# A change to a kernel

A Trainium2 kernel in raw Bass. Each change is traced through the code before it is run; then its result is given, and at the end why.

## The inputs

From the reference program:

~~~python
kernel_name = 'mk_adaln_d1_jaxref_r8_361d2b'
_drawn_inputs = setup_inputs
def setup_inputs(seed: int=0):
    np.random.seed(seed)
    _w = jnp.asarray
    def _L0_attn_setup():
        import jax, jax.numpy as jnp
        import numpy as np
        import math
        B, T, E = (2, 256, 256)
        G, QPG, D = (4, 4, 128)
        def sinusoidal_pe(t, d, dtype):
            pos = jnp.arange(t, dtype=jnp.float32)[:, None]
            i = jnp.arange(0, d, 2, dtype=jnp.float32)
            inv_freq = jnp.exp(-(jnp.log(10000.0) * i / d))
            ang = pos * inv_freq
            pe = jnp.zeros((t, d), dtype=jnp.float32)
            pe = pe.at[:, 0::2].set(jnp.sin(ang)).at[:, 1::2].set(jnp.cos(ang))
            return pe.astype(dtype)
        key = jax.random.key(seed)
        ks = jax.random.split(key, 6)
        s = lambda fan_in: 1.0 / math.sqrt(fan_in)
        return {'x': jax.random.normal(ks[0], (B, T, E), dtype=jnp.float32), 'wq': jax.random.uniform(ks[1], (E, G * QPG * D), jnp.float32, -s(E), s(E)), 'bq': jax.random.uniform(ks[2], (G * QPG * D,), jnp.float32, -s(E), s(E)), 'wkv': jax.random.uniform(ks[3], (E, 2 * G * D), jnp.float32, -s(E), s(E)), 'bkv': jax.random.uniform(ks[4], (2 * G * D,), jnp.float32, -s(E), s(E)), 'wo': jax.random.uniform(ks[5], (G * QPG * D, E), jnp.float32, -s(G * QPG * D), s(G * QPG * D))}
    _L0_attn_in = _L0_attn_setup()
    def _L0_ffn_setup():
        import jax, jax.numpy as jnp
        import numpy as np
        NUM_EXPERTS_PER_TOK = 2
        key = jax.random.key(seed)
        k1, k2, k3, k4 = jax.random.split(key, 4)
        B, S, D, O, E = (4, 256, 256, 256, 8)
        x = jax.random.normal(k1, (B, S, D), dtype=jnp.float32)
        gate_w = jax.random.normal(k2, (E, D), dtype=jnp.float32) * (1.0 / np.sqrt(D))
        expert_w = jax.random.normal(k3, (E, O, D), dtype=jnp.float32) * (1.0 / np.sqrt(D))
        expert_b = jax.random.normal(k4, (E, O), dtype=jnp.float32) * 0.01
        return {'x': x, 'gate_w': gate_w, 'expert_w': expert_w, 'expert_b': expert_b}
    _L0_ffn_in = _L0_ffn_setup()
    _L0_c = _w((lambda *s: np.random.randn(*s).astype(np.float32) * 0.05)(2, 256))
    _L0_wmod = _w((lambda *s: np.random.randn(*s).astype(np.float32) * 0.05)(256, 6 * 256) * 256 ** (-0.5))
    _d = {'L0_attn_x': _L0_attn_in['x'], 'L0_attn_wq': _L0_attn_in['wq'], 'L0_attn_bq': _L0_attn_in['bq'], 'L0_attn_wkv': _L0_attn_in['wkv'], 'L0_attn_bkv': _L0_attn_in['bkv'], 'L0_attn_wo': _L0_attn_in['wo'], 'L0_ffn_gate_w': _L0_ffn_in['gate_w'], 'L0_ffn_expert_w': _L0_ffn_in['expert_w'], 'L0_ffn_expert_b': _L0_ffn_in['expert_b'], 'L0_c': _L0_c, 'L0_wmod': _L0_wmod}
    _x0 = _d['L0_attn_x']
    _d['L0_attn_x'] = jax.random.normal(jax.random.fold_in(jax.random.key(seed), 1), (2, 1024, 256), dtype=_x0.dtype)
    del _x0
    return _d
def setup_inputs(seed=0):
    import zlib
    import numpy as np
    out = dict(_drawn_inputs(seed))
    spreads = {}
    factors = {'L0_attn_wq': 6.173,
     'L0_attn_bq': 8.0,
     'L0_attn_wkv': 3.393,
     'L0_attn_bkv': 5.693,
     'L0_attn_wo': 3.031,
     'L0_ffn_expert_b': 38.134}
    for name, (base, spread) in spreads.items():
        noise = np.random.default_rng([zlib.crc32(name.encode()), seed]).standard_normal(out[name].shape)
        drawn = base * np.exp(spread * noise) if base else spread * noise
        out[name] = jnp.asarray(drawn.astype(out[name].dtype))
    for name, factor in factors.items():
        out[name] = (out[name] * factor).astype(out[name].dtype)
    return out
~~~

## The kernel

This version passes the check below. Parts that the changes do not touch are left out, as marked.

~~~python
from contextlib import ExitStack
import numpy as np
import concourse.bass as bass
from concourse import mybir
F32 = mybir.dt.float32
F32R = mybir.dt.float32r
U32 = mybir.dt.uint32
ALU = mybir.AluOpType
ACT = mybir.ActivationFunctionType
AXIS_X = mybir.AxisListType.X
P = 128
B, T, E = 2, 1024, 256
G, QPG, D = 4, 4, 128
HEADS = G * QPG
KE = E // P
NT = T // P
CH = 512
NC = T // CH
TPC = CH // P
EXPERTS, O = 8, 256
EPS = 1e-5
SCALE = float(1.0 / np.sqrt(np.float32(D)))
MASKED = -3.0e38
FREE = 2
MIX = [0, 2, 1, 3, 4, 5, 6, 7]
BANK_READ = [max(MIX.index(2 * i), MIX.index(2 * i + 1)) + 1 for i in range(EXPERTS // 2)]
SA, CA, GA, SB, CB, GB = range(6)
STEPS = [(c, j) for c in range(NC) for j in range((c + 1) * TPC)]
NS = len(STEPS)
PT = 3
# ... lines 31 to 37 stand in the diff
PIECES = []
for _i in range(NT):
    _w = (_i + 1) * P
    if _w <= CH:
        PIECES.append((_i, 0, max(_w, 2 * P), True))
    else:
        _a = CH if _w - CH >= 2 * P else _w - 2 * P
        PIECES += [(_i, 0, _a, False), (_i, _a, _w - _a, True)]
assert len(PIECES) == NS
FIRST_PIECE = [next(q for q in range(NS) if PIECES[q][0] == i) for i in range(NT)]
def score_offset(i):
    w = (i + 1) * P
    return CH - PIECES[FIRST_PIECE[i]][2] if w > CH else 0
# ... lines 51 to 63 left out
def adaln_block(nc, x, wq, bq, wkv, bkv, wo, gate_w, expert_w, expert_b, c_in, wmod, out):
    ctx = ExitStack()
    with ctx:
        def sem(name):
            return ctx.enter_context(nc.semaphore(name))
# ... lines 69 to 83 left out
        k_hi = sb("k_hi", [P, G, T], F32R)
        k_lo = sb("k_lo", [P, G, T], F32R)
        v_hi = sb("v_hi", [P, NT, G, D], F32R)
# ... lines 87 to 91 left out
        pt_hi = sb("pt_hi", [P, PT, CH], F32R)
        pt_lo = sb("pt_lo", [P, PT, CH], F32R)
# ... lines 94 to 96 left out
        q_hi, q_lo = zip(*[(sb(f"q_hi{i}", [P, T], F32R), sb(f"q_lo{i}", [P, T], F32R)) for i in range(2)])
        raw = sb("raw", [P, 2, CH])
        o_at = here()
        o_hi, o_lo = zip(*[(sb(f"o_hi{c}", [P, CH], F32R), sb(f"o_lo{c}", [P, CH], F32R)) for c in range(NC)])
        wq_raw = sb("wq_raw", [P, KE, D])
        wq_at = here()
        wq_hi = [sb(f"wq_hi{i}", [P, KE, D], F32R) for i in range(2)]
        wq_lo = [sb(f"wq_lo{i}", [P, KE, D], F32R) for i in range(2)]
        wo_raw = sb("wo_raw", [P, E])
        wo_hi = [sb(f"wo_hi{i}", [P, E], F32R) for i in range(2)]
        wo_lo = [sb(f"wo_lo{i}", [P, E], F32R) for i in range(2)]
        pos = sb("pos", [P, T])
        v_bias = sb("v_bias", [P, CH])
# ... lines 110 to 130 left out
        vb_row = at("vb_row", [1, CH], F32, v_at + 20480)
        ones_row = at("ones_row", [1, P], F32, v_at + 22528)
        sig_tmp = at("sig_tmp", [P, 3, KE * B], F32, v_at + 23552)
        h1_raw = at("h1_raw", [P, 2, CH], F32, o_at + 4096)
# ... lines 135 to 182 left out
        ps_t = ctx.enter_context(nc.psum_tensor("ps_t", [P, 2, CH], F32))
        ps_o = ctx.enter_context(nc.psum_tensor("ps_o", [P, CH], F32))
        ps_m = ctx.enter_context(nc.psum_tensor("ps_m", [P, CH], F32))
        def kv_bank(u):
            return ps_s[:, (u % 4) // 2, (u % 2) * CH:(u % 2 + 1) * CH]
        def raw_of(u):
            return raw[:, u % 2, :]
        x_in = [sem(f"x_in{i}") for i in range(NC + B - 1)]
        c_in_set, small_in, pos_in, wkv_in = sem("c_in_set"), sem("small_in"), sem("pos_in"), sem("wkv_in")
        wmod_in = [sem(f"wmod_in{i}") for i in range(2)]
        c_t, agg_step, xn1_set = sem("c_t"), sem("agg_step"), sem("xn1_set")
        const_set, pool_step, dve_step = sem("const_set"), sem("pool_step"), sem("dve_step")
        rows_t, rows_used, sig_exp, silu_set = sem("rows_t"), sem("rows_used"), sem("sig_exp"), sem("silu_set")
        modt_mm, modt_set, vb_mm, vb_set = sem("modt_mm"), sem("modt_set"), sem("vb_mm"), sem("vb_set")
        var_set, rstd_set, xn_set = sem("var_set"), sem("rstd_set"), sem("xn_set")
        ht_mm, ht_raw, ht_hi, ht_lo = [[sem(f"{name}{b}") for b in range(B)]
                                       for name in ("ht_mm", "ht_raw", "ht_hi", "ht_lo")]
        wkv_hi_set, wkv_lo_set = sem("wkv_hi_set"), sem("wkv_lo_set")
        kv_mm, kv_raw, kv_hi, k_cut, v_cut = sem("kv_mm"), sem("kv_raw"), sem("kv_hi"), sem("k_cut"), sem("v_cut")
        shift_set = sem("shift_set")
        acc_zero = sem("acc_zero")
        wq_in, wo_in = sem("wq_in"), sem("wo_in")
        wq_cut, wo_cut, w_step = sem("wq_cut"), sem("wo_cut"), sem("w_step")
        q_mm, q_raw, q_hi_set, q_lo_set = sem("q_mm"), sem("q_raw"), sem("q_hi_set"), sem("q_lo_set")
        masked = sem("masked")
        s_mm, max_set, exp_set = sem("s_mm"), sem("max_set"), sem("exp_set")
        t_mm, pt_hi_set, pt_lo_set, pv_mm = sem("t_mm"), sem("pt_hi_set"), sem("pt_lo_set"), sem("pv_mm")
        o_hi_set, o_lo_set = sem("o_hi_set"), sem("o_lo_set")
        rsum_set, y_mm, y_add = sem("rsum_set"), sem("y_mm"), sem("y_add")
        we_in, gmod_in = sem("we_in"), sem("gmod_in")
        gmod_step = sem("gmod_step")
        we_t, we_hi_set, we_lo_set = sem("we_t"), sem("we_hi_set"), sem("we_lo_set")
        silu_b_set, gmod_mm, gmod_set = sem("silu_b_set"), sem("gmod_mm"), sem("gmod_set")
        x_again_in = [sem(f"x_again_in{b}") for b in range(B)]
        xga_set, x1_set, ln_step, ve2_set, rs2_set = (sem("xga_set"), sem("x1_set"), sem("ln_step"),
                                                      sem("ve2_set"), sem("rs2_set"))
        xn2_set, h2_t, h2_set, h2_hi_set, h2_lo_set = (
            sem("xn2_set"), sem("h2_t"), sem("h2_set"), sem("h2_hi_set"), sem("h2_lo_set"))
        gate_mm, logits_set, gate_step, gap_set, egap_set = (
            sem("gate_mm"), sem("logits_set"), sem("gate_step"), sem("gap_set"), sem("egap_set"))
        coef_set, coef_mm, coef_t_set, yb_mm, yb_set = (
            sem("coef_set"), sem("coef_mm"), sem("coef_t_set"), sem("yb_mm"), sem("yb_set"))
        moe_mm, mixed, ysum_set, ysc_set, yout_set = (
            sem("moe_mm"), sem("mixed"), sem("ysum_set"), sem("ysc_set"), sem("yout_set"))
        seen, seen_pool = sem("seen"), sem("seen_pool")
        out_done = [sem(f"out_done{i}") for i in range(2)]
# ... lines 229 to 239 left out
        def _(sp):
            sp.dma_start(c_rows[:, :], c_in).then_inc(c_in_set, 16)
            for c in range(NC):
                tiles = slice(c * TPC, (c + 1) * TPC)
# ... lines 244 to 248 left out
            for b in range(1, B):
                tiles = slice(b * NT, (b + 1) * NT)
                sp.dma_start(xs[:, tiles, :], x_tiles[:, tiles, :]).then_inc(x_in[NC + b - 1], 16)
            def load_head(n, r, g):
                if not (isinstance(n, int) and n == 0):
                    sp.wait_ge(wq_cut, n)
                sp.dma_start(wq_raw[:, :, :], wq_h[:, :, bass.ds(r + g * QPG, 1), :]
                             .rearrange("p k h d -> p k (h d)")).then_inc(wq_in, 16)
                if not (isinstance(n, int) and n == 0):
                    sp.wait_ge(wo_cut, n)
                sp.dma_start(wo_raw[:, :], wo_h[:, bass.ds(r + g * QPG, 1), :]
                             .rearrange("d h e -> d (h e)")).then_inc(wo_in, 16)
            for b in range(B):
                for g in range(G):
                    load_head(b * HEADS + g, 0, g)
                with sp.Fori(1, QPG) as r:
# ... lines 265 to 287 left out
            with sp.Fori(0, B * NT // 2 - 1) as it:
                for par in range(2):
                    store(it * 2 + par, par)
# ... lines 291 to 295 left out
        def _(pool):
# ... lines 297 to 316 left out
            def cut_wkv(b):
                for i, (hi, lo) in enumerate(((wk_hi, wk_lo), (wv_hi, wv_lo))):
                    for k in range(KE):
                        pool.wait_ge(wkv_hi_set, 4 * b + 2 * i + k + 1)
                        pool.tensor_tensor(lo[:, k, :, :], wkv_raw[:, k, :, i, :], hi[:, k, :, :].bitcast(F32),
                                           ALU.subtract).then_inc(wkv_lo_set, 1)
# ... lines 323 to 325 left out
            def keys_lo():
                for u in range(KEYS_POOL):
                    c, g = divmod(u, G)
                    part = slice(c * CH, (c + 1) * CH)
                    pool.wait_ge(kv_hi, u + 1)
                    pool.tensor_tensor(k_lo[:, g, part], raw_of(u), k_hi[:, g, part].bitcast(F32),
                                       ALU.subtract).then_inc(k_cut, 1)
                pool.wait_ge(xn_set, NT)
                inverse_deviations(0, NT, NC + 1)
            def values_lo(b):
                for j in range(NT):
                    pool.wait_ge(kv_hi, 16 * b + G * NC + j + 1)
                    pool.tensor_tensor(v_lo[:, j, :, :].rearrange("p g d -> p (g d)"), raw_of(G * NC + j),
                                       v_hi[:, j, :, :].rearrange("p g d -> p (g d)").bitcast(F32),
                                       ALU.subtract).then_inc(v_cut, 1)
            def second_hidden_lo():
                for u in range(NC * KE):
                    c, k = divmod(u, KE)
                    part = slice(T + c * CH, T + (c + 1) * CH)
                    pool.wait_ge(ht_hi[1], u + 1)
                    pool.tensor_tensor(h_lo[:, k, part], h1_raw[:, u % 2, :], h_hi[:, k, part].bitcast(F32),
                                       ALU.subtract).then_inc(ht_lo[1], 1)
            def cut_wq(n, par):
                pool.wait_ge(wq_in, (n + 1) * 16)
                if not (isinstance(n, int) and n < 2):
                    pool.wait_ge(q_mm, n * NC - 2)
                pool.sem_inc(seen_pool, 1)
                pool.tensor_scalar(wq_hi[par][:, :, :], wq_raw[:, :, :], 1.0, 1.0, ALU.mult, ALU.mult).then_inc(w_step, 1)
                pool.wait_ge(w_step, n * 2 + 1)
                pool.tensor_tensor(wq_lo[par][:, :, :], wq_raw[:, :, :], wq_hi[par][:, :, :].bitcast(F32),
                                   ALU.subtract).then_inc(wq_cut, 1)
            def cut_wo(n, par):
                pool.wait_ge(wo_in, (n + 1) * 16)
                if not (isinstance(n, int) and n < 2):
                    pool.wait_ge(y_mm, n * 4 - 4)
                pool.sem_inc(seen_pool, 1)
                pool.tensor_scalar(wo_hi[par][:, :], wo_raw[:, :], 1.0, 1.0, ALU.mult, ALU.mult).then_inc(w_step, 1)
                pool.wait_ge(w_step, n * 2 + 2)
                pool.tensor_tensor(wo_lo[par][:, :], wo_raw[:, :], wo_hi[par][:, :].bitcast(F32),
                                   ALU.subtract).then_inc(wo_cut, 1)
            for b in range(B):
                cut_wkv(b)
                cut_wq(b * HEADS, 0)
                if b == 0:
                    keys_lo()
                cut_wo(b * HEADS, 0)
                cut_wq(b * HEADS + 1, 1)
                values_lo(b)
                clear_sums(b)
                cut_wo(b * HEADS + 1, 1)
                if b == 0:
                    second_hidden_lo()
                for g in range(2, G):
                    cut_wq(b * HEADS + g, g % 2)
                    cut_wo(b * HEADS + g, g % 2)
                with pool.Fori(1, QPG) as r:
                    for g in range(G):
                        cut_wq(r * G + (b * HEADS + g), g % 2)
                        cut_wo(r * G + (b * HEADS + g), g % 2)
            def row(n):
                return acc[:, bass.ds(n, 1), :].rearrange("p n e -> p (n e)")
            def residual(n, b):
                pool.tensor_tensor(row(n), row(n), gmod[:, b, 0, :], ALU.mult).then_inc(xga_set, 1)
                pool.wait_ge(xga_set, n + 1)
                pool.sem_inc(seen_pool, 1)
                pool.tensor_tensor(row(n), row(n), x_again[:, bass.ds(n, 1), :].rearrange("p n e -> p (n e)"),
                                   ALU.add).then_inc(x1_set, 1)
            def inverse_deviation(n, par):
                pool.wait_ge(ve2_set, n + 1)
                pool.tensor_tensor(rs2[:, par, :], ve2[:, par, :], neg_half[:, 0:1], ALU.pow).then_inc(rs2_set, 1)
            def hidden_lo(n, par):
                pool.wait_ge(h2_hi_set, n + 1)
                pool.tensor_tensor(h2_lo[par][:, :, :], h2[:, par, :, :], h2_hi[par][:, :, :].bitcast(F32),
                                   ALU.subtract).then_inc(h2_lo_set, 1)
            def finish(n, b, par, use):
# ... lines 401 to 404 left out
                pool.tensor_tensor(y_sum[:, par, :], y_sum[:, par, :], gmod[:, b, 1, :], ALU.mult).then_inc(ysc_set, 1)
# ... lines 406 to 424 left out
            with pool.Fori(0, NT) as n:
# ... lines 426 to 432 left out
            for b in range(B):
# ... lines 434 to 436 left out
                with pool.Fori(1, NT // 2 - 1) as it:
                    slot(it * 2 + n0, 2, b, it + u0)
                    slot(it * 2 + (n0 + 1), 3, b, it + u0)
# ... lines 440 to 443 left out
        def _(pe):
# ... lines 445 to 474 left out
            def turn_second(u):
# ... lines 476 to 481 left out
                if SECOND_HIDDEN[u] > 8:
# ... lines 483 to 498 left out
            def queries(n, par, b, c, bank=ps_m):
                pe.wait_ge(wq_cut, n + 1)
                tokens = slice(b * T + c * CH, b * T + (c + 1) * CH)
                for k in range(KE):
                    last = product(bank[:, :], (wq_hi[par][:, k, :], wq_lo[par][:, k, :]),
                                   (h_hi[:, k, tokens], h_lo[:, k, tokens]), k == 0, k == KE - 1)
                last.then_inc(q_mm, 1)
            def score_piece(n, par, g, q, first):
                i, c0, w, ends = PIECES[q]
                if i % TPC == 0 and q == FIRST_PIECE[i]:
                    pe.wait_ge(q_lo_set, n * NC + (i // TPC + 1))
                if q == FIRST_PIECE[i] and not (first and i < 2):
                    pe.wait_ge(exp_set, n * NT + (i - 1))
                rows = slice(i * P, (i + 1) * P)
                col = score_offset(i) + c0
                keys = slice(c0, c0 + w)
                last = product(ps_s[:, i % 2, col:col + w], (q_hi[par][:, rows], q_lo[par][:, rows]),
                               (k_hi[:, g, keys], k_lo[:, g, keys]), True, True)
# ... lines 517 to 529 left out
            def weigh_values(n, g, q, first):
# ... lines 531 to 534 left out
                v = (v_hi[:, j, g, :], v_lo[:, j, g, :])
                if q in LAST_STEP:
                    last = product(ps_o[:, CH - 2 * P:CH], v, (pz_hi[:, :], pz_lo[:, :]), False, True)
                else:
                    lo = (max(j, c * TPC) - c * TPC) * P
                    last = product(ps_o[:, lo:CH], v, (pt_hi[:, q % PT, lo:CH], pt_lo[:, q % PT, lo:CH]),
                                   j == 0, False)
                last.then_inc(pv_mm, 1)
            def project(n, par, c, pair):
                if pair == 0:
                    pe.wait_ge(o_lo_set, n * NC + (c + 1))
                    if c == 0:
                        pe.wait_ge(wo_cut, n + 1)
                for i in range(2):
                    rows = slice((2 * pair + i) * P, (2 * pair + i + 1) * P)
                    last = product(ps_m[:, i * E:(i + 1) * E], (o_hi[c][:, rows], o_lo[c][:, rows]),
                                   (wo_hi[par][:, :], wo_lo[par][:, :]), True, True)
# ... lines 552 to 580 left out
            def gate(n, par, bank=ps_o):
                pe.wait_ge(h2_set, n * KE + KE)
                if not (isinstance(n, int) and n < 2):
# ... lines 584 to 588 left out
            def frame(n, l, b):
# ... lines 590 to 592 left out
                prev, nxt, nxt2 = l > 0, l + 1 < HEADS, l + 2 < HEADS
                first = isinstance(n, int) and n == 0
                for q in range(NS):
                    turn_probs(n, par, q, first)
                    if q == 0 and nxt:
                        pe.wait_ge(q_raw, n * NC + 3)
                        queries(n + 1, 1 - par, b, 1)
                    if q == 10 and nxt2:
# ... lines 601 to 604 left out
                    if nxt:
                        score_piece(n + 1, 1 - par, (l + 1) % G, q, False)
                    if q == 2 and prev:
                        if nxt:
# ... lines 609 to 625 left out
                    if first and q in SECOND_HIDDEN:
                        turn_second(SECOND_HIDDEN.index(q))
                    if b == 0 and l + 1 == HEADS and FIRST_KEYS <= q < FIRST_KEYS + G * NC:
                        keys(1, q - FIRST_KEYS)
                    if q == 8:
                        if prev:
                            pe.wait_ge(y_add, n * 4)
                        elif first:
                            pe.wait_ge(ht_raw[1], sum(s <= q for s in SECOND_HIDDEN))
# ... lines 635 to 637 left out
                    if q == 10 and not nxt:
# ... lines 639 to 653 left out
            def keys(b, u):
# ... lines 655 to 663 left out
                tokens = slice(b * T + c * CH, b * T + (c + 1) * CH)
# ... lines 665 to 683 left out
            for b in range(B):
# ... lines 685 to 709 left out
                pe.wait_ge(k_cut, G * NC * (b + 1))
# ... lines 711 to 721 left out
                frame(n0, 0, b)
                with pe.Fori(0, (HEADS - 4) // G) as it:
                    for s in range(G):
                        frame(it * G + (n0 + 1 + s), 1 + s, b)
                for l in range(HEADS - 3, HEADS):
                    frame(n0 + l, l, b)
# ... lines 728 to 772 left out
            with pe.Fori(0, B * NT // 4 - 1) as it:
                for i in range(4):
                    slot(it * 4 + (i + 1), (i + 1) % 2, True)
# ... lines 776 to 778 left out
        def _(act):
            def keep_hi(dst, src, scale=1.0):
                return nc.scalar.activation(dst, src, ACT.Copy, scale=scale)
# ... lines 782 to 784 left out
            nc.scalar.activation(sig_tmp[:, 0, :], silu_c[:, :, :].rearrange("p k b -> p (k b)"), ACT.Exp,
                                 scale=-1.0).then_inc(sig_exp, 1)
# ... lines 787 to 790 left out
            def cut_weights(b, i, halves=range(KE)):
                act.wait_ge(wkv_in, 16 * (b + 1))
                for k in halves:
                    keep_hi((wk_hi, wv_hi)[i][:, k, :, :], wkv_raw[:, k, :, i, :]).then_inc(wkv_hi_set, 1)
            def hidden(b, u):
                c, k = divmod(u, KE)
                src = ps_t[:, u % 2, :] if b == 0 else ps_m[:, :]
                mid = (raw, h1_raw)[b][:, u % 2, :]
# ... lines 799 to 801 left out
                nc.scalar.activation(mid, src, ACT.Identity, scale=modt[:, 1, k, b:b + 1],
                                     bias=modt[:, 0, k, b:b + 1]).then_inc(ht_raw[b], 1)
                act.wait_ge(ht_raw[b], u + 1)
                keep_hi(h_hi[:, k, b * T + c * CH:b * T + (c + 1) * CH], mid).then_inc(ht_hi[b], 1)
            def normalise_second(first_tile):
                act.wait_ge(shift_set, 1)
                for i in range(first_tile, first_tile + 2):
                    row = xs[:, NT + i, :]
                    nc.scalar.activation(row, row, ACT.Identity, scale=rstd[:, i:i + 1],
# ... lines 811 to 823 left out
            def probs_hi(n, q, first):
# ... lines 825 to 827 left out
                    act.wait_ge(pv_mm, n * NS + (q - PT + 1))
                lo = (max(j, c * TPC) - c * TPC) * P
                dst = pz_hi[:, P:2 * P] if q in LAST_STEP else pt_hi[:, q % PT, lo:CH]
                keep_hi(dst, ps_t[:, q % 2, lo:CH]).then_inc(pt_hi_set, 1)
            def output_hi(n, c, first):
                act.wait_ge(pv_mm, n * NS + (LAST_STEP[c] + 1))
                if not first:
                    act.wait_ge(y_mm, n * 4 + (2 * c - 2))
                keep_hi(o_hi[c][:, :], ps_o[:, :]).then_inc(o_hi_set, 1)
            def queries_hi(n, par, c):
                act.wait_ge(q_raw, n * NC + (c + 1))
                keep_hi(q_hi[par][:, c * CH:(c + 1) * CH], raw[:, c, :], SCALE).then_inc(q_hi_set, 1)
            def frame(n, l, b):
                par = l % 2
                prev, nxt, nxt2 = l > 0, l + 1 < HEADS, l + 2 < HEADS
                first = isinstance(n, int) and n == 0
                turning = b + 1 < B and l + 1 == HEADS
                for q in range(NS):
                    if turning and q == 0:
                        act.wait_ge(t_mm, n * NS)
                        cut_weights(1, 0, (0,))
                    if q == 1 and prev:
                        output_hi(n - 1, 1, isinstance(n, int) and n == 1)
                    probs_hi(n, q, first)
                    if q == LAST_STEP[0] + LAG:
                        output_hi(n, 0, first)
                    if q == (1 if turning else 0):
                        if turning:
                            cut_weights(1, 0, (1,))
                        exponentials(n, par, NT - 1)
                    if q == 0 and nxt:
                        exponentials(n + 1, 1 - par, 0)
                    if q > 1 and nxt and PIECES[q - 1][3]:
                        exponentials(n + 1, 1 - par, PIECES[q - 1][0])
                    if q == 1 and nxt:
                        queries_hi(n + 1, 1 - par, 1)
                    if q == 11 and nxt2:
                        queries_hi(n + 2, par, 0)
                    if b + 1 == B and l + 1 == HEADS:
                        if FIRST_TURN <= q < FIRST_TURN + EXPERTS // 2 * KE:
                            weights_hi(q - FIRST_TURN)
                        if q == 10:
                            hidden2(0, 0, 0, kv_bank(1))
                    if first and q in SECOND_HIDDEN:
                        hidden(1, SECOND_HIDDEN.index(q))
                    if first and q + 1 == NS:
                        act.wait_ge(ht_lo[1], NC * KE)
                    if turning:
                        if q == 2:
                            cut_weights(1, 1)
                        if FIRST_KEYS < q <= FIRST_KEYS + G * NC:
                            upper(1, q - FIRST_KEYS - 1)
            def upper(b, u):
                act.wait_ge(kv_raw, 16 * b + u + 1)
                if u < G * NC:
                    c, g = divmod(u, G)
                    dst = k_hi[:, g, c * CH:(c + 1) * CH]
                else:
                    dst = v_hi[:, u - G * NC, :, :].rearrange("p g d -> p (g d)")
                keep_hi(dst, raw_of(u)).then_inc(kv_hi, 1)
            def hidden2(n, b, par, bank=None):
                if bank is None:
                    bank = ps_t[:, par, :]
                act.wait_ge(h2_t, n + 1)
                for k in range(KE):
                    nc.scalar.activation(h2[:, par, k, :], bank[:, k * P:(k + 1) * P], ACT.Identity,
                                         scale=modt[:, 3, k, b:b + 1], bias=modt[:, 2, k, b:b + 1]).then_inc(h2_set, 1)
                act.wait_ge(h2_set, n * KE + KE)
                act.wait_ge(moe_mm, (n + 1) * 4)
                keep_hi(h2_hi[par][:, :, :], h2[:, par, :, :]).then_inc(h2_hi_set, 1)
            def read_logits(n, par, bank=ps_o):
# ... lines 899 to 909 left out
            def weights_hi(u):
                e2, k = divmod(u, KE)
                act.wait_ge(we_t, u + 1)
                keep_hi(we_hi[:, k, 2 * e2:2 * e2 + 2, :].rearrange("p x o -> p (x o)"),
                        kv_bank(2 + u % 2)).then_inc(we_hi_set, 1)
            for b in range(B):
# ... lines 916 to 936 left out
                frame(n0, 0, b)
                with act.Fori(0, (HEADS - 4) // G) as it:
                    for s in range(G):
                        frame(it * G + (n0 + 1 + s), 1 + s, b)
                for l in range(HEADS - 3, HEADS):
                    frame(n0 + l, l, b)
# ... lines 943 to 960 left out
            for b in range(B):
                n0 = b * NT
                first_slot = 1 if b == 0 else 0
                with act.Fori(0, NT // 2 - 1) as it:
                    for i in range(2):
                        slot(it * 2 + (n0 + first_slot + i), first_slot + i, b)
# ... lines 967 to 969 left out
        def _(dve):
# ... lines 971 to 978 left out
            nc.vector.tensor_tensor(flat_c, flat_c, sig_tmp[:, 2, :], ALU.mult).then_inc(silu_set, 1)
# ... lines 980 to 988 left out
            def modulation_columns(pair):
                dve.wait_ge(modt_mm, pair + 1)
                for i in range(2):
                    cols = slice(i * KE * B, (i + 1) * KE * B)
# ... lines 993 to 999 left out
            for c in range(NC):
                dve.wait_ge(rstd_set, c + 1)
                for i in range(c * TPC, (c + 1) * TPC):
                    nc.vector.tensor_scalar(xs[:, i, :], xs[:, i, :], mv[:, i, 0:1], rstd[:, i:i + 1],
                                            ALU.subtract, ALU.mult).then_inc(xn_set, 1)
                if c == 0:
                    modulation_columns(0)
            for u in range(NC * KE):
                c, k = divmod(u, KE)
                part = slice(c * CH, (c + 1) * CH)
                dve.wait_ge(ht_hi[0], u + 1)
                nc.vector.tensor_tensor(h_lo[:, k, part], raw[:, u % 2, :], h_hi[:, k, part].bitcast(F32),
                                        ALU.subtract).then_inc(ht_lo[0], 1)
# ... lines 1013 to 1018 left out
            def kv_raw_part(b, u):
                if 2 <= u < G * NC:
                    dve.wait_ge(k_cut, G * NC * b + u - 1)
                elif G * NC <= u < G * NC + NC:
                    dve.wait_ge(q_lo_set, b * HEADS * NC + (u - G * NC + 1))
# ... lines 1024 to 1027 left out
                else:
                    dve.wait_ge(q_lo_set, b * HEADS * NC)
                dve.wait_ge(kv_mm, 16 * b + u + 1)
                if u < G * NC:
                    c, g = divmod(u, G)
                    last = nc.vector.scalar_tensor_tensor(raw_of(u), kv_bank(u),
                                                          qk_bias[:, HEADS + g:HEADS + g + 1],
                                                          pos[:, c * CH:(c + 1) * CH], ALU.add, ALU.add)
                else:
                    last = nc.vector.tensor_tensor(raw_of(u), ps_t[:, u % 2, :], v_bias[:, :], ALU.add)
                last.then_inc(kv_raw, 1)
            def second_shift():
                dve.wait_ge(rstd_set, NC + 1)
                nc.vector.scalar_tensor_tensor(var_eps[:, :], mv[:, :, 0], -1.0, rstd[:, :], ALU.mult,
                                               ALU.mult).then_inc(shift_set, 1)
            def keys_lo(b, u):
                c, g = divmod(u, G)
                part = slice(c * CH, (c + 1) * CH)
                if b == 0 and u == KEYS_POOL:
                    dve.wait_ge(k_cut, KEYS_POOL)
                dve.wait_ge(kv_hi, 16 * b + u + 1)
                nc.vector.tensor_tensor(k_lo[:, g, part], raw_of(u), k_hi[:, g, part].bitcast(F32),
                                        ALU.subtract).then_inc(k_cut, 1)
            def mask_tile(n, i):
                col = score_offset(i) + i * P
                own = ps_s[:, i % 2, col:col + P]
                dve.wait_ge(s_mm, n * NT + (i + 1))
                nc.vector.tensor_tensor(own, own, mask[:, :], ALU.add).then_inc(masked, 1)
            def maxima(n, par, i):
                w = (i + 1) * P
                col = score_offset(i)
                dve.wait_ge(masked, n * NT + (i + 1))
                nc.vector.tensor_reduce(neg_max[:, par, i:i + 1], ps_s[:, i % 2, col:col + w], AXIS_X, ALU.max,
                                        negate=True).then_inc(max_set, 1)
            def probs_lo(n, q):
# ... lines 1063 to 1065 left out
                hi_t, lo_t = [(z[:, P:2 * P] if q in LAST_STEP else t[:, q % PT, lo:CH])
                              for z, t in ((pz_hi, pt_hi), (pz_lo, pt_lo))]
                nc.vector.tensor_tensor(lo_t, ps_t[:, q % 2, lo:CH], hi_t.bitcast(F32),
                                        ALU.subtract).then_inc(pt_lo_set, 1)
            def output_lo(n, c):
                dve.wait_ge(o_hi_set, n * NC + (c + 1))
                nc.vector.tensor_tensor(o_lo[c][:, :], ps_o[:, :], o_hi[c][:, :].bitcast(F32),
                                        ALU.subtract).then_inc(o_lo_set, 1)
            def queries_raw(n, g, b, c, r, after=None, bank=ps_m):
                head = r + g * QPG
                bias = qk_bias[:, head:head + 1] if isinstance(head, int) else qk_bias[:, bass.ds(head, 1)]
                if after:
                    dve.wait_ge(*after)
                else:
                    dve.wait_ge(q_lo_set, n * NC + (c - 1))
                dve.wait_ge(q_mm, n * NC + (c + 1))
                nc.vector.scalar_tensor_tensor(raw[:, c, :], bank[:, :], bias, pos[:, c * CH:(c + 1) * CH],
                                               ALU.add, ALU.add).then_inc(q_raw, 1)
            def queries_lo(n, par, c):
                part = slice(c * CH, (c + 1) * CH)
                dve.wait_ge(q_hi_set, n * NC + (c + 1))
                nc.vector.scalar_tensor_tensor(q_lo[par][:, part], raw[:, c, :], SCALE,
                                               q_hi[par][:, part].bitcast(F32), ALU.mult,
                                               ALU.subtract).then_inc(q_lo_set, 1)
            def sum_inverse(n, par, c):
                part = slice(c * TPC, (c + 1) * TPC)
                dve.wait_ge(exp_set, n * NT + (c + 1) * TPC)
                nc.vector.reciprocal(rsum[:, par, part], sums[:, par, part]).then_inc(rsum_set, 1)
            def add_projection(n, par, b, c, pair):
                dve.wait_ge(y_mm, n * 4 + (2 * c + pair + 1))
                if pair == 0:
                    dve.wait_ge(rsum_set, n * NC + (c + 1))
                for i in range(2):
                    tile = c * TPC + 2 * pair + i
                    row = acc[:, b * NT + tile, :]
                    last = nc.vector.scalar_tensor_tensor(row, ps_m[:, i * E:(i + 1) * E],
                                                          rsum[:, par, tile:tile + 1], row, ALU.mult, ALU.add)
                last.then_inc(y_add, 1)
            def frame(n, l, b, r):
                par, g = l % 2, l % G
                prev, nxt, nxt2 = l > 0, l + 1 < HEADS, l + 2 < HEADS
                turning = b + 1 < B and l + 1 == HEADS
                for q in range(NS):
# ... lines 1109 to 1113 left out
                    tile = PIECES[q][0] if nxt and PIECES[q][3] else None
# ... lines 1115 to 1119 left out
                        maxima(n + 1, 1 - par, tile)
                    probs_lo(n, q)
                    if turning and q == 1:
                        maxima(n, par, NT - 1)
                    if unit is not None and q + 1 == NS:
                        kv_raw_part(1, unit)
                    if tile is not None and q in (0, 11):
                        mask_tile(n + 1, tile)
                    if q == LAST_STEP[0] + LAG:
                        output_lo(n, 0)
                    if q == 10 and nxt2:
                        queries_raw(n + 2, (l + 2) % G, b, 0, r(2))
                    if q == 11 and nxt2:
                        queries_lo(n + 2, par, 0)
                    if tile is not None and tile != 1 and not (b + 1 < B and l + 2 == HEADS and q + 1 == NS):
                        maxima(n + 1, 1 - par, tile)
                    if q == 2:
                        sum_inverse(n, par, 0)
                    if q == 6:
                        sum_inverse(n, par, 1)
                    if q == 0 and nxt:
                        queries_raw(n + 1, (l + 1) % G, b, 1, r(1))
                    if q == 2 and nxt:
                        queries_lo(n + 1, 1 - par, 1)
                    if q == 2 and prev:
                        add_projection(n - 1, 1 - par, b, 0, 1)
                    if q == 4 and prev:
                        add_projection(n - 1, 1 - par, b, 1, 0)
                    if q == 6 and prev:
                        add_projection(n - 1, 1 - par, b, 1, 1)
                    if q == 8:
                        add_projection(n, par, b, 0, 0)
                    if q == 11 and not nxt:
                        add_projection(n, par, b, 0, 1)
                    if unit is not None:
# ... lines 1155 to 1175 left out
            def repeat_silu():
                for k in range(KE):
                    for b in range(B):
                        last = nc.vector.tensor_scalar(silu_b[:, k, b, :], ident[:, :], 0.0, silu_c[:, k, b:b + 1],
                                                       ALU.mult, ALU.add)
                last.then_inc(silu_b_set, 1)
            def weights_lo(u):
# ... lines 1183 to 1185 left out
                nc.vector.tensor_tensor(lo, kv_bank(2 + u % 2), hi.bitcast(F32), ALU.subtract).then_inc(we_lo_set, 1)
            def modulation_part(b, i):
                g = (ps_m[:, :], kv_bank(0))[b]
                sign, size = [t[:, :, :].rearrange("p m e -> p (m e)") for t in (g_sign, g_size)]
                if i == 0:
# ... lines 1191 to 1193 left out
                    nc.vector.tensor_scalar(sign, g, 0.0, 2.0, ALU.is_ge, ALU.mult).then_inc(gmod_step, 1)
                elif i == 1:
                    nc.vector.tensor_scalar(size, g, -1.0, 0.25, ALU.mult, ALU.max).then_inc(gmod_step, 1)
# ... lines 1197 to 1199 left out
                else:
                    dve.wait_ge(gmod_step, 3 * b + 3)
                    nc.vector.scalar_tensor_tensor(gmod[:, b, :, :].rearrange("p m e -> p (m e)"), sign, -1.0, size,
                                                   ALU.add, ALU.mult).then_inc(gmod_set, 1)
            def row(n):
                return acc[:, bass.ds(n, 1), :].rearrange("p n e -> p (n e)")
            def statistics(n, par):
                if not (isinstance(n, int) and n < 2):
# ... lines 1208 to 1215 left out
            def normalise(n, par):
                if not (isinstance(n, int) and n < 2):
                    dve.wait_ge(h2_t, n - 1)
                dve.wait_ge(rs2_set, n + 1)
                nc.vector.tensor_scalar(xn2[:, par, :], row(n), mv2[:, par, 0:1], rs2[:, par, :],
                                        ALU.subtract, ALU.mult).then_inc(xn2_set, 1)
            for b in range(B):
                n0 = b * HEADS
                nk = G * NC
                if b == 0:
                    dve.wait_ge(pos_in, 16)
                    dve.wait_ge(vb_set, 1)
                    for u in range(nk):
# ... lines 1229 to 1240 left out
                        if u > KEYS_POOL:
# ... lines 1242 to 1245 left out
                queries_raw(n0, 0, b, 0, 0, after=(k_cut, nk * (b + 1)))
                queries_lo(n0, 0, 0)
                kv_raw_part(b, nk)
                queries_raw(n0, 0, b, 1, 0, after=(k_cut, nk * (b + 1)), bank=ps_o)
                if b > 0:
                    add_projection(n0 - 1, 1, b - 1, 1, 0)
                queries_lo(n0, 0, 1)
# ... lines 1253 to 1256 left out
                for i in range(NT):
                    if i + 1 == NT:
                        queries_lo(n0 + 1, 1, 0)
# ... lines 1260 to 1266 left out
                frame(n0, 0, b, lambda d: d // G)
                with dve.Fori(0, (HEADS - 4) // G) as it:
                    for s in range(G):
                        frame(it * G + (n0 + 1 + s), 1 + s, b, lambda d, s=s, it=it: it + (1 + s + d) // G)
                for l in range(HEADS - 3, HEADS):
                    frame(n0 + l, l, b, lambda d, l=l: (l + d) // G)
            def choose(n, par):
# ... lines 1274 to 1277 left out
                nc.vector.tensor_scalar(gap[:, par, :], top_v[:, par, 1:2], top_v[:, par, 0:1], None,
                                        ALU.subtract).then_inc(gap_set, 1)
# ... lines 1280 to 1287 left out
                nc.vector.tensor_tensor(wtop[:, par, 1:2], egap[:, par, :], wtop[:, par, 0:1],
                                        ALU.mult).then_inc(gate_step, 1)
                nc.vector.tensor_scalar(coef1[:, par, :], iota8[:, :], top_f[:, par, 0:1], wtop[:, par, 0:1],
                                        ALU.is_equal, ALU.mult)
                dve.wait_ge(gate_step, n * 7 + 6)
                nc.vector.tensor_scalar(coef2[:, par, :], iota8[:, :], top_f[:, par, 1:2], wtop[:, par, 1:2],
                                        ALU.is_equal, ALU.mult).then_inc(gate_step, 1)
# ... lines 1295 to 1297 left out
            def mix(n, par, places):
                for place in places:
# ... lines 1300 to 1311 left out
                    if e == 0:
                        last = nc.vector.tensor_scalar(y, src, weight, None, ALU.mult)
                    else:
                        last = nc.vector.scalar_tensor_tensor(y, src, weight, y_bias[:, par, :] if e == 1 else y,
                                                              ALU.mult, ALU.add)
# ... lines 1317 to 1332 left out
            with dve.Fori(0, B * NT // 4 - 1) as it:
                for i in range(4):
                    slot(it * 4 + i, i % 2, 3)
# ... lines 1336 to 1358 left out
~~~

## The check

Each version is built for the chip and then run in the instruction-level simulator with its race detector on. The run must end, and the outputs must be finite and agree with the reference within bounds. A version can fail by a data race, a semaphore race, a deadlock, NaN or inf, wrong values, a read of memory that it has not written, or a refusal by the build. The simulator fills memory that was never written with NaN and refuses most reads of bytes that still belong to an earlier tile. The race detector takes semaphore waits and drains, with what follows from them, as order. Queue order serves between TensorE's matmuls and transposes, except in the row-tile case below; on another engine it does not order a compute instruction's write after an earlier compute instruction's read, whatever the distance. It also counts as data races, when nothing orders them, two engines on one PSUM bank and 32-partition quadrant, reads included; two matmuls from different row tiles of one tiling mode into one bank and quadrant; and two Pool instructions in which different Q7 cores both read or both write the same 16 partitions, the cores being counted from each operand's start partition. A wait on an engine's compute instruction covers its earlier compute instructions. Most reads of SBUF or PSUM bytes last written under another tensor's name are refused, padding included.

## Change 1, to the kernel above

~~~diff
--- before.py
+++ after.py
@@ -31,7 +31,7 @@
 LAG = 2
 LAST_STEP = [max(q for q in range(NS) if STEPS[q][0] == c) for c in range(NC)]
 KEYS_POOL = 4
-SECOND_HIDDEN = [2, 4, 6, 7]
+SECOND_HIDDEN = [6, 7, 7, 9]
 FIRST_KEYS = 3
 SECOND_MODULATION = [1, 2, 6, 7]
 FIRST_TURN = 2
~~~

### Trace

1. The diff has one hunk. `SECOND_HIDDEN` goes from `[2, 4, 6, 7]` to `[6, 7, 7, 9]`. It is read in the TensorE frame (`turn_second`, and the wait at q == 8), in the ScalarE frame (`hidden(1, ...)`), and in `turn_second` itself (`if SECOND_HIDDEN[u] > 8:`). It touches ps_m, h1_raw and the second batch's half of h_hi and h_lo, and the semaphores ht_mm[1], ht_raw[1], ht_hi[1] and ht_lo[1]. No shape, allocation or operand changes.

2. How many units does each engine now trace? Both frames select with `if first and q in SECOND_HIDDEN:` and then take `SECOND_HIDDEN.index(q)`. NS is 4 + 8 = 12, so q runs 0 to 11, and `first` holds only for n the integer 0, the call `frame(n0, 0, b)` with b = 0. Before the change, q = 2, 4, 6, 7 gave u = 0, 1, 2, 3. After it, q = 6 gives index 0, q = 7 gives index 1, and q = 9 gives index 3. The test runs once per q and `index` returns the first match, so the second 7 yields nothing. Unit u = 2 (c = 1, k = 0) is issued by neither engine.

3. What counts does the rest of the code still ask for? NC * KE = 2 * 2 = 4.
   - TensorE at q == 8 with `first` (prev is False since l = 0): `pe.wait_ge(ht_raw[1], sum(s <= q for s in SECOND_HIDDEN))`. The sum over 6, 7, 7, 9 of s <= 8 is 3. The old list gave 4, matching four units traced by then.
   - ScalarE at q + 1 == NS: `act.wait_ge(ht_lo[1], NC * KE)`, that is 4.
   - Pool in `second_hidden_lo`: `pool.wait_ge(ht_hi[1], u + 1)` for u = 0..3, so up to 4.

4. Can ht_raw[1] reach 3 before TensorE passes q = 8? Its increments come from `.then_inc(ht_raw[b], 1)` inside `hidden`, one per call with b = 1. The printed calls are the three of step 2. Calls u = 0 at q = 6 and u = 1 at q = 7 bring it to 2. The third is `hidden(1, 3)` at ScalarE's q = 9. Its source is ps_m, filled by `turn_second(3)`, which TensorE issues at q = 9, behind its own blocked wait at q = 8.

5. Does ScalarE's `hidden(1, 3)` really depend on that TensorE work? Its opening lines 799 to 801 are left out, so the ht_mm wait there is unseen. Two cases cover it. If ScalarE waits for the product, TensorE waits at 3 with the semaphore at 2, and ScalarE waits on TensorE: a cycle. If it did not wait, ht_raw[1] would reach 3 and release TensorE. The next printed line in `hidden` is then `act.wait_ge(ht_raw[b], u + 1)` with u = 3, needing 4 while only three increments exist in all. ScalarE stops there for ever.

6. Is there a further source of ht_raw[1]? The semaphore is also used by `hidden(0, ...)`, but as ht_raw[0], a separate entry of the list. Nothing printed adds to ht_raw[1] elsewhere.

7. The Pool side agrees. ht_hi[1] gets one increment per completed `hidden`, so it reaches 2. Pool takes u = 0 and u = 1 and halts at u = 2 wanting 3. ht_lo[1] stops at 2, so ScalarE's final wait for 4 could not be met either.

8. Could another failure come earlier? Units 0 and 1 move later, to q = 6 and 7. In the first frame ps_m takes `queries(n + 1, 1 - par, b, 1)` at q = 0, read by `queries_raw` at VectorE's q == 0. The projection branches at 2, 4 and 6 need `prev`, which is False, so ps_m has no other printed user until the projection at q = 8. The guards of `turn_second` on lines 476 to 481 are not shown. h1_raw slots 0 and 1 are each written once before the stop, so no reuse is reached. h_hi columns of unit 2 stay unwritten, but batch 1 queries are far behind the stop.

9. Weighing: the dropped unit makes the wait for 3 at q = 8 unmeetable on every schedule, with the waits for 4 behind it as well. Unwritten h_hi bytes would matter only later and are never reached. The forecast is a hang in the first head's frame, with TensorE, ScalarE and Pool all waiting on second-batch hidden counts.

Verdict before the run: it deadlocks (chance of passing: 2 in 100).

### Result

The version deadlocked.

~~~text
DeadlockException: Deadlock detected!
simulate(): machine quiescent with 7 timeline(s) still parked — deadlock:
  Core 0: ACT waits for PE, PE waits for ACT.
  The program has branches, so an instruction said to be still to come may never run.
  Core 0: ACT is stuck at I-5703 (EventSemaphore, just before kernel.py:781): t_mm (Sem156) is 9 and must be >= 10. PE I-1482 (Matmult, kernel.py:528) would add 1, but comes 9 instructions after I-1472, where PE is stuck; 182 more instructions would add to it.
  Core 0: PE is stuck at I-1472 (EventSemaphore, just before kernel.py:446): ht_raw1 (Sem129) is 2 and must be >= 3. ACT I-5707 (Activation, kernel.py:802) would add 1, but comes 3 instructions after I-5703, where ACT is stuck.
  Core 0: SP is stuck at I-169 (DMACopy, kernel.py:255): wq_cut (Sem145) is 2 and must be >= 3. PL I-463 (TensorTensor, kernel.py:355) would add 1, but comes 4 instructions after I-455, where PL is stuck; 13 more instructions would add to it.
  Core 0: DVE is stuck at I-7646 (EventSemaphore, just before kernel.py:1101): y_mm (Sem163) is 0 and must be >= 1. PE I-1478 (Matmult, kernel.py:448) would add 1, but comes 6 instructions after I-1472, where PE is stuck; 63 more instructions would add to it.
  Core 0: PL is stuck at I-455 (TensorTensor, kernel.py:346): ht_hi1 (Sem131) is 2 and must be >= 3. ACT I-5709 (Activation, kernel.py:781) would add 1, but comes 4 instructions after I-5703, where ACT is stuck.
~~~

## Trying a fix

Step 2 found it: the repeated 7 drops unit 2. PE's ht_raw1 wait, 2 against 3, is step 4's; ACT wanting t_mm 10 stops at q = 9 behind it, and PL wanting ht_hi1 3 is step 7's. A distinct 8 restores the unit and keeps the late placement.

~~~diff
--- before.py
+++ after.py
@@ -32,5 +32,5 @@
 LAST_STEP = [max(q for q in range(NS) if STEPS[q][0] == c) for c in range(NC)]
 KEYS_POOL = 4
-SECOND_HIDDEN = [6, 7, 7, 9]
+SECOND_HIDDEN = [6, 7, 8, 9]
 FIRST_KEYS = 3
 SECOND_MODULATION = [1, 2, 6, 7]
~~~

At q = 8 turn_second(2) precedes the wait for 3 and the projection; ACT had already passed probs_hi for q = 8, so hidden(1, 2) can supply it. Unit 3 then brings every count to 4. The remaining risk is ps_m: the left-out guards must order unit 3 after the projection's read and the queries at q = 10 after unit 3's read. The test for > 8 suggests that they do. Chance of passing: 82 in 100.

The patched version passed the check.

The run confirms that a distinct 8 cures the fault: unit 2 is traced and every wait can be met, though the patched version was not run on a chip. It gives up no part of the late placement. The list `[5, 6, 7, 9]`, which is also distinct and rising, is an untested alternative. Putting 5 in the place of one 7 would not do: `index` would then issue a later unit before an earlier one, and `act.wait_ge(ht_raw[b], u + 1)` in `hidden` would ask for more increments than had been made. The forecast's "suggests that they do" and its `probs_hi` reading rest on left-out lines; the pass shows no race on ps_m but not which line orders it.

## Why change 1 failed

The deciding rule comes from the code: `q in SECOND_HIDDEN` traces once per q and `index` returns the first match, while `sum(s <= q for s in SECOND_HIDDEN)` counts entries. Before the change four distinct entries kept the two in agreement. A chip would hang too, since the Trainium skill's hang-debugging page lists unsatisfiable semaphore waits as a cause of kernel hangs (not run).

The trace in hindsight. Steps 2 to 4 decided it, and step 7 holds for Pool.

Step 5 has a false alternative: "If it did not wait, ht_raw[1] would reach 3 and release TensorE". ACT never reaches `hidden(1, 3)`; it parks earlier, on `t_mm`. That step rested on left-out lines and looked for the closing edge inside `hidden`.

Step 9 is false in "TensorE, ScalarE and Pool all waiting on second-batch hidden counts": ScalarE waits on `t_mm`.

The result settles that the cycle closes whatever the unseen opening lines of `hidden` say.

To carry over. When a change edits a schedule list used through `q in LIST` and `LIST.index(q)`, check that its entries are distinct, that they rise where the waits count the units in order, and recount every wait derived from the list's entries or from a fixed unit total.
